# Attention phase: when and in which order the vector engine multiplies the head outputs by the gate, and where it waits for the scalar engine's squares

A Trainium2 kernel in raw Bass, reviewed for correctness before it was run.

## The reference

~~~python
import numpy as np
import jax
import jax.numpy as jnp
def _softmax(x, axis=-1):
    return jax.nn.softmax(x, axis=axis)
def _gelu(x):
    return jax.nn.gelu(x, approximate=True)
def _silu(x):
    return jax.nn.silu(x)
def _sigmoid(x):
    return jax.nn.sigmoid(x)
def _layernorm(x, axis=-1, eps=1e-05):
    m = jnp.mean(x, axis=axis, keepdims=True)
    v = jnp.var(x, axis=axis, keepdims=True)
    return (x - m) / jnp.sqrt(v + eps)
def _scatter_add(tgt, idx, src, axis=0):
    return tgt.at[idx].add(src)
def _segment_sum(src, seg, n):
    return jax.ops.segment_sum(src, seg, n)
kernel_name = 'mk_decoder_postln_d1_seqx_r4_291969'
def setup_inputs(seed: int=0):
    np.random.seed(seed)
    _w = jnp.asarray
    def _rec_inputs():
        import jax
        import jax.numpy as jnp
        _rk = jax.random.key(seed)
        x = 7.22e-05 + 1 * jax.random.normal(jax.random.fold_in(_rk, 1), (4, 512, 512), jnp.float32)
        _lenS = 512 - jax.random.randint(jax.random.fold_in(_rk, 7), (4,), 0, max(1, 512 // 4) + 1, jnp.int32)
        _lenS2 = 512 - jax.random.randint(jax.random.fold_in(_rk, 8), (4,), 0, max(1, 512 // 4) + 1, jnp.int32)
        _ctx_512P = jax.random.normal(jax.random.fold_in(_rk, 11), (4, 16, 128), jnp.float32)
        _ctx_512c = jax.random.dirichlet(jax.random.fold_in(_rk, 511), 0.3 * jnp.ones((16,), jnp.float32), (4, 512))
        _ctx_512t = jnp.einsum('bsk,bkd->bsd', _ctx_512c, _ctx_512P)
        _ctx_512t = _ctx_512t * jax.lax.rsqrt(jnp.mean(jnp.square(_ctx_512t)) + 1e-12) * 0.953939
        ctx_512 = -0.000514642 + 1.00011 * (_ctx_512t + 0.3 * jax.random.normal(jax.random.fold_in(_rk, 611), (4, 512, 128), jnp.float32))
        return (x, ctx_512)
    x, ctx_512 = _rec_inputs()
    def _L0_attn_setup():
        import jax, jax.numpy as jnp
        import numpy as np
        B, T, D = (1, 512, 512)
        H, DK, DV, M = (16, 64, 128, 64)
        KEY_DIM, VALUE_DIM = (H * DK, H * DV)
        EPS = 1e-05
        CLAMP_MIN, CLAMP_MAX = (-32.0, 32.0)
        XAVIER_GAIN = 2.0 ** (-2.5)
        def _chunk_abc(q, k, v, s):
            scale = q.shape[-1] ** (-0.5)
            z = jax.lax.cumlogsumexp(s, axis=2)
            g = jnp.exp(jnp.concatenate([z[:, :, :1], z[:, :, :-1]], axis=2) - z)
            p = jnp.exp(s - z)
            tfirst = lambda x: jnp.moveaxis(x, 2, 0)
            qT, kT, vT, pT, gT = map(tfirst, (q * scale, k, v, p, g))
            b, h = (q.shape[0], q.shape[1])
            hk0 = jnp.zeros((b, h, q.shape[-1], s.shape[-1]), q.dtype)
            def step_k(hk, x):
                q_t, k_t, p_t, g_t = x
                hk = hk * g_t[:, :, None, :] + k_t[..., None] * p_t[:, :, None, :]
                return (hk, jnp.einsum('bhk,bhkm->bhm', q_t, hk))
            _, okT = jax.lax.scan(step_k, hk0, (qT, kT, pT, gT))
            pvT = jax.nn.softmax(okT, axis=-1)
            hv0 = jnp.zeros((b, h, s.shape[-1], v.shape[-1]), q.dtype)
            def step_v(hv, x):
                pv_t, v_t, p_t, g_t = x
                hv = hv * g_t[..., None] + p_t[..., None] * v_t[:, :, None, :]
                return (hv, jnp.einsum('bhm,bhmv->bhv', pv_t, hv))
            _, ovT = jax.lax.scan(step_v, hv0, (pvT, vT, pT, gT))
            return jnp.moveaxis(ovT, 0, 2)
        key = jax.random.key(seed)
        ks = jax.random.split(key, 8)
        def w(k, fan_in, fan_out):
            std = XAVIER_GAIN * np.sqrt(2.0 / (fan_in + fan_out))
            return jax.random.normal(k, (fan_in, fan_out), jnp.float32) * std
        return {'hidden_states': jax.random.normal(ks[0], (B, T, D), jnp.float32), 'Wq': w(ks[1], D, KEY_DIM), 'Wk': w(ks[2], D, KEY_DIM), 'Wv': w(ks[3], D, VALUE_DIM), 'Wg': w(ks[4], D, VALUE_DIM), 'Ws': w(ks[5], D, H * M), 'Wo': w(ks[6], VALUE_DIM, D), 'g_norm_weight': jnp.ones((DV,), jnp.float32)}
    _L0_attn_all = _L0_attn_setup()
    _L0_attn_in = {k: v for k, v in _L0_attn_all.items() if k in ('Wq', 'Wk', 'Wv', 'Wg', 'Ws', 'Wo', 'g_norm_weight')}
    del _L0_attn_all
    def _L0_xattn_setup():
        import jax, jax.numpy as jnp
        import numpy as np
        B, S, E = (2, 512, 512)
        QH, KVH = (32, 8)
        D = E // QH
        G = QH // KVH
        DROPOUT = 1.0
        key = jax.random.key(seed)
        k1, k2, k3 = jax.random.split(key, 3)
        q = jax.random.normal(k1, (B, S, E), dtype=jnp.float32)
        k = jax.random.normal(k2, (B, S, E // G), dtype=jnp.float32)
        v = jax.random.normal(k3, (B, S, E // G), dtype=jnp.float32)
        return {'q': q, 'k': k, 'v': v}
    _L0_xattn_all = _L0_xattn_setup()
    _L0_xattn_in = {k: v for k, v in _L0_xattn_all.items() if k in ()}
    del _L0_xattn_all
    def _L0_ffn_setup():
        import jax, jax.numpy as jnp
        import numpy as np
        HIDDEN = 512
        INTER = 1408
        B, S = (2, 512)
        def _ternary(key, shape):
            return jax.random.randint(key, shape, -1, 2).astype(jnp.float32)
        key = jax.random.key(seed)
        ks = jax.random.split(key, 7)
        x = jax.random.normal(ks[0], (B, S, HIDDEN), dtype=jnp.float32)
        gate_w = _ternary(ks[1], (INTER, HIDDEN))
        up_w = _ternary(ks[2], (INTER, HIDDEN))
        down_w = _ternary(ks[3], (HIDDEN, INTER))
        gate_s = jax.random.uniform(ks[4], (INTER,), minval=0.01, maxval=0.1, dtype=jnp.float32)
        up_s = jax.random.uniform(ks[5], (INTER,), minval=0.01, maxval=0.1, dtype=jnp.float32)
        down_s = jax.random.uniform(ks[6], (HIDDEN,), minval=0.01, maxval=0.1, dtype=jnp.float32)
        return {'x': x, 'gate_w': gate_w, 'up_w': up_w, 'down_w': down_w, 'gate_s': gate_s, 'up_s': up_s, 'down_s': down_s}
    _L0_ffn_all = _L0_ffn_setup()
    _L0_ffn_in = {k: v for k, v in _L0_ffn_all.items() if k in ('gate_w', 'up_w', 'down_w', 'gate_s', 'up_s', 'down_s')}
    del _L0_ffn_all
    return {'x': x, 'ctx_512': ctx_512, 'L0_attn_Wq': _L0_attn_in['Wq'], 'L0_attn_Wk': _L0_attn_in['Wk'], 'L0_attn_Wv': _L0_attn_in['Wv'], 'L0_attn_Wg': _L0_attn_in['Wg'], 'L0_attn_Ws': _L0_attn_in['Ws'], 'L0_attn_Wo': _L0_attn_in['Wo'], 'L0_attn_g_norm_weight': _L0_attn_in['g_norm_weight'], 'L0_ffn_gate_w': _L0_ffn_in['gate_w'], 'L0_ffn_up_w': _L0_ffn_in['up_w'], 'L0_ffn_down_w': _L0_ffn_in['down_w'], 'L0_ffn_gate_s': _L0_ffn_in['gate_s'], 'L0_ffn_up_s': _L0_ffn_in['up_s'], 'L0_ffn_down_s': _L0_ffn_in['down_s']}
def reference(x, ctx_512, L0_attn_Wq, L0_attn_Wk, L0_attn_Wv, L0_attn_Wg, L0_attn_Ws, L0_attn_Wo, L0_attn_g_norm_weight, L0_ffn_gate_w, L0_ffn_up_w, L0_ffn_down_w, L0_ffn_gate_s, L0_ffn_up_s, L0_ffn_down_s):
    import jax
    import jax.numpy as jnp
    def _L0_attn_ref(hidden_states, Wq, Wk, Wv, Wg, Ws, Wo, g_norm_weight):
        import jax, jax.numpy as jnp
        import numpy as np
        B, T, D = (1, 512, 512)
        H, DK, DV, M = (16, 64, 128, 64)
        KEY_DIM, VALUE_DIM = (H * DK, H * DV)
        EPS = 1e-05
        CLAMP_MIN, CLAMP_MAX = (-32.0, 32.0)
        XAVIER_GAIN = 2.0 ** (-2.5)
        def _chunk_abc(q, k, v, s):
            scale = q.shape[-1] ** (-0.5)
            z = jax.lax.cumlogsumexp(s, axis=2)
            g = jnp.exp(jnp.concatenate([z[:, :, :1], z[:, :, :-1]], axis=2) - z)
            p = jnp.exp(s - z)
            tfirst = lambda x: jnp.moveaxis(x, 2, 0)
            qT, kT, vT, pT, gT = map(tfirst, (q * scale, k, v, p, g))
            b, h = (q.shape[0], q.shape[1])
            hk0 = jnp.zeros((b, h, q.shape[-1], s.shape[-1]), q.dtype)
            def step_k(hk, x):
                q_t, k_t, p_t, g_t = x
                hk = hk * g_t[:, :, None, :] + k_t[..., None] * p_t[:, :, None, :]
                return (hk, jnp.einsum('bhk,bhkm->bhm', q_t, hk))
            _, okT = jax.lax.scan(step_k, hk0, (qT, kT, pT, gT))
            pvT = jax.nn.softmax(okT, axis=-1)
            hv0 = jnp.zeros((b, h, s.shape[-1], v.shape[-1]), q.dtype)
            def step_v(hv, x):
                pv_t, v_t, p_t, g_t = x
                hv = hv * g_t[..., None] + p_t[..., None] * v_t[:, :, None, :]
                return (hv, jnp.einsum('bhm,bhmv->bhv', pv_t, hv))
            _, ovT = jax.lax.scan(step_v, hv0, (pvT, vT, pT, gT))
            return jnp.moveaxis(ovT, 0, 2)
        b, t, _ = hidden_states.shape
        to_heads = lambda x, d: jnp.transpose(x.reshape(b, t, H, d), (0, 2, 1, 3))
        q = to_heads(hidden_states @ Wq, DK)
        k = to_heads(hidden_states @ Wk, DK)
        v = to_heads(hidden_states @ Wv, DV)
        s = jnp.clip(to_heads(hidden_states @ Ws, M), CLAMP_MIN, CLAMP_MAX)
        o = jnp.transpose(_chunk_abc(q, k, v, s), (0, 2, 1, 3))
        g = (hidden_states @ Wg).reshape(b, t, H, DV)
        o = o * jax.lax.rsqrt(jnp.mean(jnp.square(o), axis=-1, keepdims=True) + EPS) * g_norm_weight
        o = o * (g * jax.nn.sigmoid(g))
        return o.reshape(b, t, VALUE_DIM) @ Wo
    def _L0_xattn_ref(q, k, v):
        import jax, jax.numpy as jnp
        import numpy as np
        B, S, E = (2, 512, 512)
        QH, KVH = (32, 8)
        D = E // QH
        G = QH // KVH
        DROPOUT = 1.0
        b, s, _ = q.shape
        qh = q.reshape(b, s, KVH, G, D).transpose(0, 2, 3, 1, 4)
        kh = k.reshape(b, s, KVH, D).transpose(0, 2, 1, 3)
        vh = v.reshape(b, s, KVH, D).transpose(0, 2, 1, 3)
        scale = 1.0 / jnp.sqrt(jnp.float32(D))
        scores = jnp.einsum('bkgsd,bktd->bkgst', qh, kh) * scale
        attn = jax.nn.softmax(scores, axis=-1) / DROPOUT
        out = jnp.einsum('bkgst,bktd->bkgsd', attn, vh)
        return out.transpose(0, 3, 1, 2, 4).reshape(b, s, E)
    def _L0_ffn_ref(x, gate_w, up_w, down_w, gate_s, up_s, down_s):
        import jax, jax.numpy as jnp
        import numpy as np
        HIDDEN = 512
        INTER = 1408
        B, S = (2, 512)
        def _ternary(key, shape):
            return jax.random.randint(key, shape, -1, 2).astype(jnp.float32)
        b, s, h = x.shape
        xf = x.reshape(b * s, h)
        g = jnp.einsum('th,ih->ti', xf, gate_w) * gate_s
        u = jnp.einsum('th,ih->ti', xf, up_w) * up_s
        hdn = jax.nn.silu(g) * u
        out = jnp.einsum('ti,hi->th', hdn, down_w) * down_s
        return out.reshape(b, s, -1)
    x = _layernorm(x + _L0_attn_ref(x, L0_attn_Wq, L0_attn_Wk, L0_attn_Wv, L0_attn_Wg, L0_attn_Ws, L0_attn_Wo, L0_attn_g_norm_weight), axis=-1)
    x = _layernorm(x + _L0_xattn_ref(x, ctx_512, ctx_512), axis=-1)
    x = _layernorm(x + _L0_ffn_ref(x, L0_ffn_gate_w, L0_ffn_up_w, L0_ffn_down_w, L0_ffn_gate_s, L0_ffn_up_s, L0_ffn_down_s), axis=-1)
    return x
_drawn_inputs = setup_inputs
def setup_inputs(seed=0):
    import zlib
    import numpy as np
    out = dict(_drawn_inputs(seed))
    spreads = {'L0_attn_g_norm_weight': (1.0, 0.6)}
    factors = {'L0_attn_Wq': 8.0,
     'L0_attn_Wk': 8.0,
     'L0_attn_Wv': 3.925,
     'L0_attn_Wg': 3.9,
     'L0_attn_Ws': 8.0,
     'L0_attn_Wo': 3.909}
    for name, (base, spread) in spreads.items():
        noise = np.random.default_rng([zlib.crc32(name.encode()), seed]).standard_normal(out[name].shape)
        drawn = base * np.exp(spread * noise) if base else spread * noise
        out[name] = jnp.asarray(drawn.astype(out[name].dtype))
    for name, factor in factors.items():
        out[name] = (out[name] * factor).astype(out[name].dtype)
    return out
~~~

## The kernel before

This version passed the check below.

Parts that the change does not touch are left out, as marked.

~~~python
import concourse.bass as bass
from concourse import mybir
from contextlib import ExitStack
F32 = mybir.dt.float32
F32R = mybir.dt.float32r
ALU = mybir.AluOpType
ACT = mybir.ActivationFunctionType
AX = mybir.AxisListType
P = 128
B = 4
T = 512
D = 512
KT = D // P
TT = T // P
NTT = B * TT
EPS = 1e-5
PAIRS = 8
DK = 64
DV = 128
NSTEP = PAIRS * B
QK_SCALE = DK ** -0.5
CLAMP = 32.0
PROJ = 7
S, VG, Q, K = 0, 1, 5, 6
CHUNKS = [[(0, 0, 0)], [(3, 0, 3 * P), (1, P, P)], [(2, 0, 2 * P)]]
CHUNK_AT = [0, 512, 1024]
CHUNK_LEN = [512, 512, 256]
CHUNK_MASK = [1, 0, 1]
KEY_AT = [0, 512 + P, 1024, 512]
CAUSAL = 1280
QH = 32
KVH = 8
DH = 16
X_SCALE = DH ** -0.5
ROWS = 64
TILES = 5
MAXROW = 3 * DH
UNITS = B * 4
INTER = 1408
IC = INTER // P
# ... lines 41 to 49 left out
class Norm:
    def __init__(self, ctx, nc, name, acc, slots):
        self.nc, self.acc = nc, acc
        self.stats = ctx.enter_context(nc.sbuf_tensor(name + "_stats", [P, slots, TT, 6], F32))
        self.mv = ctx.enter_context(nc.sbuf_tensor(name + "_mv", [P, slots, TT, 2], F32))
        self.rstd = ctx.enter_context(nc.sbuf_tensor(name + "_rstd", [P, slots, TT], F32))
        self.eps = ctx.enter_context(nc.sbuf_tensor(name + "_eps", [P, TT], F32))
        self.minus_half = ctx.enter_context(nc.sbuf_tensor(name + "_minus_half", [P, TT], F32))
        self.const_ready = ctx.enter_context(nc.semaphore(name + "_const"))
        self.stats_ready = ctx.enter_context(nc.semaphore(name + "_stats_ready"))
        self.mv_ready = ctx.enter_context(nc.semaphore(name + "_mv_ready"))
        self.var_ready = ctx.enter_context(nc.semaphore(name + "_var_ready"))
        self.rstd_ready = ctx.enter_context(nc.semaphore(name + "_rstd_ready"))
        self.done = ctx.enter_context(nc.semaphore(name + "_done"))
# ... lines 64 to 92 left out
def phase_attention(nc, x, Wq, Wk, Wv, Wg, Ws, Wo, gw, acc, ident, norm):
    with ExitStack() as ctx:
        def sb(name, shape, dt=F32):
            return ctx.enter_context(nc.sbuf_tensor("a_" + name, shape, dt))
        def sem(name):
            return ctx.enter_context(nc.semaphore("a_" + name))
# ... lines 99 to 140 left out
        ps = ctx.enter_context(nc.psum_tensor("a_ps", [P, 8, 512], F32))
# ... lines 142 to 146 left out
        HALF = [slice(0, DK), slice(DK, P)]
        def x_bank(b, k):
            return (ch + ob)[k] if b == 0 else ch[k % 2]
        first_x_in = [sem(f"first_x_in{half}") for half in range(2)]
        x_in = [sem(f"x_in{b}") for b in range(B)]
        gw_in = sem("gw_in")
# ... lines 153 to 178 left out
        pvT_done = sem("pvT_done")
        o_done = sem("o_done")
        e_done = sem("e_done")
        left_hi_ready = sem("left_hi_ready")
# ... lines 183 to 188 left out
        pv_ready = sem("pv_ready")
        sq_done = sem("sq_done")
        e_ready = sem("e_ready")
        left_ready = sem("left_ready")
# ... lines 193 to 212 left out
        FAC = 5
# ... lines 214 to 238 left out
        def _(sp):
            load_s(sp, 0)
            for half in range(2):
                sp.dma_start(acc[:, 2 * half:2 * half + 2, :],
                             x[0, 2 * P * half:2 * P * (half + 1)].rearrange("(t p) d -> p t d", p=P))\
                    .then_inc(first_x_in[half], 16)
            load_vgqk(sp, 0)
            for b in range(1, B):
# ... lines 247 to 257 left out
        def _(pool):
# ... lines 259 to 298 left out
            def factor(n):
                wait(pool, sq_done, 2 * n + 2)
                wait(pool, rs_ready, n + 1)
                nc.gpsimd.tensor_tensor(f1[:, :], rs[:, :], rs[:, :], ALU.mult).then_inc(fac, 1)
# ... lines 303 to 345 left out
        def _(pe):
# ... lines 347 to 438 left out
            def values(n, j):
# ... lines 440 to 447 left out
                for t in range(1, TT):
                    for h in range(2):
                        mm = pe.matmul(ob[h][:, t * P:(t + 1) * P], wT[HALF[h], t * P:(t + 1) * P],
                                       state[HALF[h], t - 1, :], start=False, stop=True, skip_group_check=True)
                mm.then_inc(o_done, 1)
            def transpose_e(m):
                pe.wait_ge(eT_ready, m + 1)
# ... lines 455 to 472 left out
                next_project(VG + 1)
                pe.wait_ge(okn_ready, n + 1)
                transpose4(tb, [okn[:, t * P:(t + 1) * P] for t in range(TT)]).then_inc(ok_done, 1)
                if at(n, 0) or at(n, 1):
                    transpose_x(n + 2)
                if not first:
                    project_out(n, p if j else p - 1)
                pe.wait_ge(pv_ready, n + 1)
                transpose4(okb, [pv[:, 2 * t:2 * t + 2, :].rearrange("p h m -> p (h m)") for t in range(TT)])\
                    .then_inc(pvT_done, 1)
                states(n, j)
                next_project(VG + 2, VG + 3)
                pe.wait_ge(left_ready, 2 * n + 2)
                pe.wait_ge(right_ready, 2 * n + 2)
                if at(n, 0) or at(n, 1):
                    pe.wait_ge(xlo_ready, (n + 3) * KT)
                diagonals(n)
                next_project(Q, K)
                if not last:
                    transpose_e(n + 1)
                values(n, j)
            pe.wait_ge(const_ready, 1)
            for half in range(2):
                pe.wait_ge(first_x_in[half], 16)
                for k in range(KT):
                    for t in (2 * half, 2 * half + 1):
                        mm = pe.transpose(x_bank(0, k)[:, t * P:(t + 1) * P], acc[:, t, k * P:(k + 1) * P], ident[:, :])
                    if half:
                        mm.then_inc(xt_done, 1)
            pe.wait_ge(xlo_ready, KT)
            for i in range(PROJ):
                project(0, i, 0, 0)
                if i == VG:
                    transpose_x(1)
            transpose_e(0)
            pe.wait_ge(xlo_ready, 2 * KT)
            each_pair(pe, step)
            out_rows(NSTEP)
            project_out(NSTEP, PAIRS - 1)
        @block.scalar
        def _(act):
            def high_x(b):
                for k in range(KT):
                    act.wait_ge(xt_done, b * KT + k + 1)
                    nc.scalar.copy(xT_hi[:, k, b * T:(b + 1) * T], x_bank(b, k)).then_inc(xhi_ready, 1)
            def high_left(src):
                nc.scalar.copy(left_hi[:, :], src).then_inc(left_hi_ready, 1)
            def high_right(src):
                nc.scalar.copy(right_hi[:, :], src).then_inc(right_hi_ready, 1)
            def copy_proj(m, i, b):
                act.wait_ge(proj_done, PROJ * m + i + 1)
                bank = pj[(b + i) % 2]
                if i == Q:
                    high_right(bank)
                elif i == K:
                    high_left(bank)
                elif i == S:
                    act.wait_ge(clip_done, m + 1)
                    nc.scalar.activation(eT[:, :], eT[:, :], ACT.Exp).then_inc(eT_ready, 1)
                else:
                    nc.scalar.copy(v[:, b % 2, i - VG, :], bank[:, 0:2 * DV]).then_inc(v_ready, 1)
                    wait(act, og_ready, 2 * (m - 1))
                    nc.scalar.activation(gate[:, b % 2, i - VG, :], bank[:, 2 * DV:4 * DV], ACT.Tanh,
                                         scale=0.5).then_inc(tanh_ready, 1)
            def copy_chunks(n):
                act.wait_ge(chunk_done, 3 * n + 1)
                nc.scalar.copy(causal[:, 0, 0:T], ch[0]).then_inc(chunk_act, 1)
                act.wait_ge(chunk_done, 3 * n + 2)
                nc.scalar.copy(causal[:, 0, CHUNK_AT[1]:CHUNK_AT[1] + T], okb).then_inc(chunk_act, 1)
            def copy_oT(n):
                for h in range(2):
                    wait(act, oT_done, 2 * (n - 1) + h + 1)
                    nc.scalar.activation(oT_hi[:, h, :], ob[h], ACT.Copy,
                                         scale=gw_half[:, 0:1]).then_inc(oThi_ready, 1)
            def copy_e(m):
                act.wait_ge(e_done, m + 1)
                nc.scalar.copy(e[:, :, :].rearrange("p i c -> p (i c)"), tb).then_inc(e_ready, 1)
            def step(n, p, j, first, last):
                b1 = (j + 1) % B
                def next_proj(*groups):
                    for i in groups:
                        if not last:
                            copy_proj(n + 1, i, b1)
                copy_chunks(n)
                act.wait_ge(chunk_done, 3 * n + 3)
                high_left(eT[:, :])
                next_proj(S, VG)
                if not first:
                    copy_oT(n)
                next_proj(VG + 1)
                act.wait_ge(sub_ready, n + 1)
                nc.scalar.activation(pv, pv, ACT.Exp, scale=QK_SCALE).then_inc(pv_ready, 1)
                if at(n, 0) or at(n, 1):
                    high_x(n + 2)
                act.wait_ge(wT_ready, n + 1)
                high_right(wT)
                next_proj(VG + 2, VG + 3)
                act.wait_ge(diag_done, n + 1)
                next_proj(Q, K)
                if not last:
                    copy_e(n + 1)
                for half in range(2):
                    act.wait_ge(o_done, n + 1)
                    for t in range(TT):
                        g = 2 * t + half
                        sq = nc.scalar.activation(squares[:, g, 0:DV], ob[half][:, t * P:(t + 1) * P], ACT.Square,
                                                  scale=DV ** -0.5, accum_out=ss[:, g:g + 1])
                    sq.then_inc(sq_done, 1)
            high_x(0)
            for i in range(PROJ):
                copy_proj(0, i, 0)
                if i == VG:
                    high_x(1)
            copy_e(0)
            act.wait_ge(gw_ready, 1)
            each_pair(act, step)
            copy_oT(NSTEP)
        @block.vector
        def _(dve):
            def low_x(b):
                for k in range(KT):
                    dve.wait_ge(xhi_ready, b * KT + k + 1)
                    nc.vector.tensor_tensor(xT_lo[:, k, b * T:(b + 1) * T], x_bank(b, k),
                                            xT_hi[:, k, b * T:(b + 1) * T].bitcast(F32), ALU.subtract)\
                        .then_inc(xlo_ready, 1)
            def low_left(src, turn):
                dve.wait_ge(left_hi_ready, turn + 1)
                nc.vector.tensor_tensor(left_lo[:, :], src, left_hi[:, :].bitcast(F32), ALU.subtract)\
                    .then_inc(left_ready, 1)
            def low_right(src, turn):
                dve.wait_ge(right_hi_ready, turn + 1)
                nc.vector.tensor_tensor(right_lo[:, :], src, right_hi[:, :].bitcast(F32), ALU.subtract)\
                    .then_inc(right_ready, 1)
            def clip(m, b):
                dve.wait_ge(proj_done, PROJ * m + 1)
                nc.vector.tensor_scalar(eT[:, :], pj[b % 2], CLAMP, -CLAMP, ALU.min, ALU.max).then_inc(clip_done, 1)
            def gating(m, i, b):
                dve.wait_ge(tanh_ready, 4 * m + i)
                nc.vector.scalar_tensor_tensor(out=gate[:, b % 2, i - VG, :], in0=gate[:, b % 2, i - VG, :],
                                               scalar=1.0, in1=pj[(b + i) % 2][:, 2 * DV:4 * DV], op0=ALU.add,
                                               op1=ALU.mult).then_inc(gate_ready, 1)
            def inverse_z(m):
                dve.wait_ge(eT_ready, m + 1)
                nc.vector.tensor_tensor_scan(rz[:, :], eT[:, :], eT[:, :], 0.0, ALU.add, ALU.bypass)\
                    .then_inc(scan_done, 1)
                dve.wait_ge(scan_done, m + 1)
                nc.vector.reciprocal(rz[:, 0:T // 2], rz[:, 0:T // 2]).then_inc(rz_ready, 1)
            def inverse_z_rest():
                nc.vector.reciprocal(rz[:, T // 2:T], rz[:, T // 2:T]).then_inc(rz_ready, 1)
            def mask_chunks(n):
                for c, h, bank in ((0, 1, ch[1]), (1, 1, tb), (2, 0, ch[0]), (2, 1, ch[1])):
                    dve.wait_ge(chunk_done, 3 * n + c + 1)
                    blocks = CHUNK_LEN[c] // P
                    nc.vector.tensor_tensor(causal[:, h, CHUNK_AT[c]:CHUNK_AT[c] + CHUNK_LEN[c]],
                                            bank[:, 0:CHUNK_LEN[c]],
                                            mask[:, CHUNK_MASK[c]:CHUNK_MASK[c] + blocks, :].rearrange("p a t -> p (a t)"),
                                            ALU.mult).then_inc(chunk_dve, 1)
            def mask_diagonal_blocks(n):
                dve.wait_ge(diag_done, n + 1)
                for h in range(2):
                    masked_h = nc.vector.tensor_tensor(causal[:, h, 0:T].rearrange("p (i t) -> p i t", t=P),
                                                       ch[h].rearrange("p (i t) -> p i t", t=P),
                                                       mask[:, 0:1, :].broadcast_to([P, TT, P]), ALU.mult)
                masked_h.then_inc(diag_masked, 1)
            def running_states(n):
                dve.wait_ge(states_done, n + 1)
                nc.vector.tensor_copy(state[:, 0, :], tb[:, 0:DV]).then_inc(state_ready, 1)
                for i in range(1, TT - 1):
                    dve.wait_ge(state_ready, 3 * n + i)
                    nc.vector.tensor_tensor(state[:, i, :], state[:, i - 1, :], tb[:, i * DV:(i + 1) * DV], ALU.add)\
                        .then_inc(state_ready, 1)
            def low_oT(n):
                for h in range(2):
                    wait(dve, oThi_ready, 2 * (n - 1) + h + 1)
                    nc.vector.scalar_tensor_tensor(out=oT_lo[:, h, :], in0=ob[h],
                                                   scalar=gw_half[:, 0:1], in1=oT_hi[:, h, :].bitcast(F32),
                                                   op0=ALU.mult, op1=ALU.subtract).then_inc(oTlo_ready, 1)
            def add_out(n, b):
                for t in range(TT):
                    wait(dve, wo_done, 4 * (n - 1) + t + 1)
                    a = acc[:, TT * b + t, :]
                    nc.vector.tensor_tensor(a, a, ob[t % 2], ALU.add).then_inc(added, 1)
            def statistics(n, b):
                dve.wait_ge(added, 4 * n)
                norm.statistics(b, b)
                dve.wait_ge(norm.stats_ready, b + 1)
                norm.aggregate(b)
            def step(n, p, j, first, last):
                b1 = (j + 1) % B
                norm_now = at(p, PAIRS - 1) and j > 0
                mask_chunks(n)
                low_left(eT[:, :], 2 * n + 1)
                if not last:
                    dve.wait_ge(left_ready, 2 * n + 2)
                    clip(n + 1, b1)
                inverse_z_rest()
                if not last:
                    gating(n + 1, VG, b1)
                dve.wait_ge(okT_done, n + 1)
                dve.wait_ge(rz_ready, 2 * n + 2)
                nc.vector.tensor_tensor(okn, okb, rz[:, :], ALU.mult).then_inc(okn_ready, 1)
                if not first:
                    low_oT(n)
                if not last:
                    gating(n + 1, VG + 1, b1)
                dve.wait_ge(ok_done, n + 1)
                scores = tb.rearrange("p (g m) -> p g m", m=DK)
                nc.vector.tensor_reduce(mx[:, :], scores, AX.X, ALU.max).then_inc(mx_ready, 1)
                dve.wait_ge(mx_ready, n + 1)
                nc.vector.tensor_tensor(pv, scores,
                                        mx[:, :].rearrange("p (g o) -> p g o", o=1).broadcast_to([P, 2 * TT, DK]),
                                        ALU.subtract).then_inc(sub_ready, 1)
                if at(n, 0) or at(n, 1):
                    low_x(n + 2)
                dve.wait_ge(pv_ready, n + 1)
                nc.vector.tensor_reduce(rowsum[:, :], pv, AX.X, ALU.add).then_inc(sum_ready, 1)
                if not first:
                    add_out(n, (j - 1) % B)
                dve.wait_ge(pvT_done, n + 1)
                nc.vector.tensor_tensor(wT, okb, rz[:, :], ALU.mult).then_inc(wT_ready, 1)
                dve.wait_ge(sum_ready, n + 1)
                nc.vector.reciprocal(rs[:, :], rowsum[:, :]).then_inc(rs_ready, 1)
                dve.wait_ge(wT_ready, n + 1)
                low_right(wT, 2 * n + 1)
                running_states(n)
                if norm_now:
                    statistics(n, j - 1)
                if not last:
                    gating(n + 1, VG + 2, b1)
                    gating(n + 1, VG + 3, b1)
                mask_diagonal_blocks(n)
                if norm_now:
                    norm.apply(dve, j - 1, j - 1, j - 1)
                if not last:
                    inverse_z(n + 1)
                    low_right(pj[(b1 + Q) % 2], 2 * n + 2)
                    low_left(pj[(b1 + K) % 2], 2 * n + 2)
                for half in range(2):
                    dve.wait_ge(sq_done, 2 * n + half + 1)
                    nc.vector.tensor_tensor(og[:, :, :].rearrange("p (t h) c -> p t h c", h=2)[:, :, half, :],
                                            ob[half].rearrange("p (t c) -> p t c", c=DV),
                                            gate[:, j % 2, :, half * DV:(half + 1) * DV], ALU.mult).then_inc(og_ready, 1)
            low_x(0)
            dve.wait_ge(vg_hi_ready, 1)
            nc.vector.tensor_tensor(vg_lo[:, :, :], vg_raw, vg_hi[:, :, :].bitcast(F32), ALU.subtract)\
                .then_inc(vg_ready, 1)
            clip(0, 0)
            for i in range(4):
                gating(0, VG + i, 0)
                if i == 0:
                    low_x(1)
            low_right(pj[Q % 2], 0)
            low_left(pj[K % 2], 0)
            inverse_z(0)
            dve.wait_ge(const_ready, 3)
            each_pair(dve, step)
            low_oT(NSTEP)
            add_out(NSTEP, B - 1)
def phase_cross(nc, ctx_in, acc, ident, norm):
    with ExitStack() as ctx:
        def sb(name, shape, dt=F32):
            return ctx.enter_context(nc.sbuf_tensor("x_" + name, shape, dt))
        def sem(name):
            return ctx.enter_context(nc.semaphore("x_" + name))
        xrows = sb("xrows", [P, 2, TT, P])
        krows = sb("krows", [P, 2, TT, 2 * DH])
        cv = sb("cv", [P, 4, TT, 2, 32])
        xq = sb("xq", [P, 2, TT, 8, ROWS])
        kn = sb("kn", [P, 2, TT, 2, ROWS])
        qs = sb("qs", [P, 4, 4, T], F32R)
        ks = sb("ks", [P, 4, 2, T], F32R)
        prob = sb("prob", [P, 4, 2, T])
        nm = sb("nm", [P, 2, TT, 2, 4])
        mhl = sb("mhl", [P, 2, TT, 2, 2, 4])
        mT = sb("mT", [16, 2, T])
        avs = sb("avs", [P, 2, T])
        rec = sb("rec", [P, 2, TT, 4])
        avn = sb("avn", [P, 2, TT, 4, DH])
        zero = sb("zero", [P, 1, 1, 1])
        ps = ctx.enter_context(nc.psum_tensor("x_ps", [P, 8, 512], F32))
        mxb = [ps[:, 0, :], ps[:, 1, :], ps[:, 2, :]]
        exb = [ps[:, 3, :], ps[:, 4, :], ps[:, 5, :]]
        avb = ps[:, 6, :]
        trb = ps[:, 7, :]
        HALF = [slice(0, ROWS), slice(ROWS, P)]
        rows_in = [sem(f"rows_in{i}") for i in range(2)]
        keys_in = [sem(f"keys_in{i}") for i in range(2)]
        cleared = sem("cleared")
        const_ready = sem("const_ready")
        values_ready = sem("values_ready")
        first_hi = sem("first_hi")
        first_ready = sem("first_ready")
        ops_hi = sem("ops_hi")
        ops_ready = sem("ops_ready")
        opsT_done = sem("opsT_done")
        opsT_ready = sem("opsT_ready")
        max_done = sem("max_done")
        max_read = sem("max_read")
        mhi_ready = sem("mhi_ready")
        mhl_ready = sem("mhl_ready")
        mT_done = sem("mT_done")
        mT_ready = sem("mT_ready")
        mrow_in = sem("mrow_in")
        score_done = [sem(f"score_done{par}") for par in range(2)]
        exp_done = [sem(f"exp_done{par}") for par in range(2)]
        av_done = sem("av_done")
        avs_ready = sem("avs_ready")
        avT_done = sem("avT_done")
        rec_ready = sem("rec_ready")
        avn_ready = sem("avn_ready")
        added = sem("added")
        block = ctx.enter_context(nc.Block())
        EARLY = 6
        def operand_bank(u, i):
            return ps[:, 7 - i, :] if isinstance(u, int) and u == 0 else trb
        def max_turns(first, q, s):
            if first and q == 0 and s < 8:
                catch_up = 8 - EARLY
                return [(1, 2 * s + EARLY), (1, 2 * s + EARLY + 1)] if s < catch_up else [(1, s + 8)]
            return [(1, s + 8)] if s < 8 else [(2, s - 8)]
        def max_bank(u, q, i, par):
            if isinstance(u, int) and u == 0:
                return ps[:, (2 * i + par) % 6, :]
            return mxb[(32 * q + 2 * i + par) % 3]
        def score_bank(q, s, par):
            return exb[(32 * q + 2 * s + 1 - par) % 3]
        def each_batch(eng, body):
            body(0, True, False)
            with eng.Fori(1, B - 1) as b:
                body(b, False, False)
            body(B - 1, False, True)
        @block.sync
        def _(sp):
            def put_max_rows(u, q):
                sp.wait_ge(mT_ready, u + 1)
                for par in range(2):
                    for part in range(2):
                        row = ROWS * par + MAXROW + part
                        sp.dma_start(qs[row:row + 1, q, :, :].bitcast(F32),
                                     mT[8 * par + 4 * part:8 * par + 4 * part + 4, q % 2, :]).then_inc(mrow_in, 16)
            def get_rows(u, b, q):
                wait(sp, ops_ready, u - 1)
                wait(sp, values_ready, u - 1)
                if not (isinstance(u, int) and u < 3):
                    sp.dma_start(xrows[:, q % 2, :, :], acc[:, bass.ds(b * TT, TT), P * q:P * (q + 1)])\
                        .then_inc(rows_in[q % 2], 16)
                sp.dma_start(krows[:, q % 2, :, :], keys[:, bass.ds(b * TT, TT), 2 * DH * q:2 * DH * (q + 1)])\
                    .then_inc(keys_in[q % 2], 16)
            keys = ctx_in.rearrange("b (t p) d -> p (b t) d", p=P)
            for q in range(4):
                get_rows(q, 0, q)
            put_max_rows(0, 0)
            def body(b, first, last):
                for q in range(4):
                    if not (last and q == 3):
                        put_max_rows(b * 4 + q + 1, (q + 1) % 4)
                    if not last:
                        get_rows(b * 4 + q + 4, b + 1, q)
                if first:
                    sp.wait_ge(norm.done, TT * B)
            each_batch(sp, body)
        @block.gpsimd
        def _(pool):
            nc.gpsimd.memset(zero[:, :, :, :], 0.0).then_inc(cleared, 1)
            for buf in range(2):
                nc.gpsimd.memset(xq[:, buf, :, :, MAXROW:ROWS].rearrange("p t h r -> p (t h) r"), 0.0)\
                    .then_inc(cleared, 1)
                nc.gpsimd.memset(kn[:, buf, :, :, MAXROW + 2:ROWS].rearrange("p t g r -> p (t g) r"), 0.0)\
                    .then_inc(cleared, 1)
                nc.gpsimd.memset(kn[:, buf, :, :, MAXROW:MAXROW + 2].rearrange("p t g r -> p (t g) r"), 1.0)\
                    .then_inc(cleared, 1)
            pool.wait_ge(cleared, 7)
            def plus_zero(out, in_):
                return nc.gpsimd.tensor_tensor(out, in_, zero[:, :, :, :].broadcast_to(in_.shape), ALU.add)
            def rounded(out, in_):
                return plus_zero(out.bitcast(F32R), in_)
            def operands(u, b, q):
                wait(pool, opsT_done, TILES * (u - 1))
                pool.wait_ge(keys_in[q % 2], 16 * (2 * b + q // 2 + 1))
                if isinstance(u, int) and u < 3:
                    rows = acc[:, 0:TT, P * q:P * (q + 1)]
                else:
                    pool.wait_ge(rows_in[q % 2], 16 * (2 * b + q // 2 + 1 - (2 - q % 2)))
                    rows = xrows[:, q % 2]
                rows = rows.rearrange("p t (h c) -> p t h c", c=DH)
                x = xq[:, q % 2]
                split_rows = not (isinstance(u, int) and u == 0)
                keys = krows[:, q % 2].rearrange("p t (h c) -> p t h c", c=DH)
                k = kn[:, q % 2]
                if split_rows:
                    rounded(x[:, :, :, 0:DH], rows)
                    rounded(x[:, :, :, DH:2 * DH], rows)
                rounded(k[:, :, :, 0:DH], keys)
                rounded(k[:, :, :, 2 * DH:3 * DH], keys).then_inc(ops_hi, 1)
                pool.wait_ge(ops_hi, u + 1)
                if split_rows:
                    nc.gpsimd.tensor_tensor(x[:, :, :, 2 * DH:3 * DH].bitcast(F32R), rows, x[:, :, :, 0:DH],
                                            ALU.subtract)
                nc.gpsimd.tensor_tensor(k[:, :, :, DH:2 * DH].bitcast(F32R), keys, k[:, :, :, 0:DH], ALU.subtract)\
                    .then_inc(ops_ready, 1)
                wait(pool, av_done, 8 * (u - 3))
                plus_zero(cv[:, q, :, :, 0:DH], keys).then_inc(values_ready, 1)
            def split_max(u, q):
                pool.wait_ge(max_read, 32 * (u + 1))
                wait(pool, mT_done, u - 1)
                m = mhl[:, q % 2]
                rounded(m[:, :, :, 0, :], nm[:, q % 2]).then_inc(mhi_ready, 1)
                pool.wait_ge(mhi_ready, u + 1)
                nc.gpsimd.tensor_tensor(m[:, :, :, 1, :].bitcast(F32R), nm[:, q % 2], m[:, :, :, 0, :], ALU.subtract)\
                    .then_inc(mhl_ready, 1)
            for q in range(3):
                if q == 1:
                    nc.gpsimd.memset(cv[:, :, :, :, DH + 1:32].rearrange("p q t g c -> p (q t g) c"), 0.0)\
                        .then_inc(const_ready, 1)
                    nc.gpsimd.memset(cv[:, :, :, :, DH:DH + 1].rearrange("p q t g c -> p (q t g) c"), 1.0)\
                        .then_inc(const_ready, 1)
                operands(q, 0, q)
            split_max(0, 0)
            def body(b, first, last):
                for q in range(4):
                    u = b * 4 + q
                    if not (last and q == 3):
                        split_max(u + 1, (q + 1) % 4)
                    if not (last and q >= 1):
                        operands(u + 3, b if q == 0 else b + 1, (q + 3) % 4)
                    if q == 0 and not first:
                        norm.inverse_deviation(pool, 0, B + b - 1)
                    if q == 1 and first:
                        norm.inverse_deviation(pool, B - 1, B - 1)
            each_batch(pool, body)
        @block.tensor
        def _(pe):
            def transpose_operands(u, q, i):
                if i == 0:
                    pe.wait_ge(ops_ready, u + 1)
                for t in range(TT):
                    src = kn[:, q % 2, t, :, :] if i == 0 else xq[:, q % 2, t, 2 * (i - 1):2 * i, :]
                    src = src.rearrange("p h r -> p (h r)")
                    mm = pe.transpose(operand_bank(u, i)[:, t * P:(t + 1) * P], src, ident[:, :])
# ... lines 912 to 1145 left out
def phase_ffn(nc, gate_w, up_w, down_w, gate_s, up_s, down_s, out, acc, ident, norm):
    with ExitStack() as ctx:
        def sb(name, shape, dt=F32):
            return ctx.enter_context(nc.sbuf_tensor("f_" + name, shape, dt))
        def sem(name):
            return ctx.enter_context(nc.semaphore("f_" + name))
# ... lines 1152 to 1163 left out
        ds = sb("ds", [P, KT])
        half = sb("half", [P, IC])
        now = sb("now", [P, 2])
        h = sb("h", [P, 2, T])
        h_hi = sb("h_hi", [P, 2, T], F32R)
        h_lo = sb("h_lo", [P, 2, T], F32R)
        ps = ctx.enter_context(nc.psum_tensor("f_ps", [P, 8, 512], F32))
# ... lines 1171 to 1210 left out
        def _(sp):
# ... lines 1212 to 1226 left out
            for b in range(B):
                for half in range(2):
                    sp.wait_ge(norm.done, TT * (2 * B + b) + 2 * half + 2)
                    tiles = slice(TT * b + 2 * half, TT * b + 2 * half + 2)
                    sp.dma_start(out[b, 2 * P * half:2 * P * (half + 1)].rearrange("(t p) d -> p t d", p=P),
                                 acc[:, tiles, :]).then_inc(stored, 16)
            sp.wait_ge(stored, 2 * 16 * B)
        @block.gpsimd
        def _(pool):
            nc.gpsimd.memset(half[:, :], 0.5).then_inc(half_ready, 1)
            def scale_down(c):
                pool.wait_ge(raw_down_in, 16 * (c + 1))
# ... lines 1239 to 1249 left out
            pool.wait_ge(scales_in, 32)
            nc.gpsimd.tensor_tensor(gs_half[:, :], gs_half[:, :], half[:, :], ALU.mult).then_inc(scales_ready, 1)
            pool.wait_ge(scales_ready, 1)
            nc.gpsimd.tensor_tensor(both[:, :], gs_half[:, :], us[:, :], ALU.mult).then_inc(scales_ready, 1)
# ... lines 1254 to 1454 left out
def decoder_layer(nc, x, ctx_in, Wq, Wk, Wv, Wg, Ws, Wo, gw, gate_w, up_w, down_w, gate_s, up_s, down_s, out):
    with ExitStack() as ctx:
        acc = ctx.enter_context(nc.sbuf_tensor("acc", [P, NTT, D], F32))
        ident = ctx.enter_context(nc.sbuf_tensor("ident", [P, P], F32))
# ... lines 1459 to 1462 left out
_INS = ['x', 'ctx_512', 'L0_attn_Wq', 'L0_attn_Wk', 'L0_attn_Wv', 'L0_attn_Wg', 'L0_attn_Ws', 'L0_attn_Wo',
        'L0_attn_g_norm_weight', 'L0_ffn_gate_w', 'L0_ffn_up_w', 'L0_ffn_down_w', 'L0_ffn_gate_s', 'L0_ffn_up_s',
        'L0_ffn_down_s']
_OUTS = [((4, 512, 512), 'float32')]
def kernel(**inputs):
# ... lines 1468 to 1473 left out
    for name in _INS:
        a = _np.ascontiguousarray(inputs[name])
        arrays[f"in_{name}_dram"] = a
        args.append(nc.dram_tensor(f"in_{name}_dram", a.shape, _mybir.dt.from_np(a.dtype), kind="ExternalInput").ap())
    for i, (shape, dtype) in enumerate(_OUTS):
        dt = _mybir.dt.from_np(_np.dtype(dtype))
        args.append(nc.dram_tensor(f"out_{i}_dram", shape, dt, kind="ExternalOutput").ap())
# ... lines 1481 to 1484 left out
~~~

## The change

At the end of each attention step the scalar engine squares the two head outputs for the RMS norm, and the vector engine multiplies the same outputs by the gate. The change lets the vector engine start as soon as the tensor engine reports `o_done`, instead of after each half's squares. It takes the halves in the order 1, 0, so that the two engines begin on different PSUM banks. The wait on `sq_done` moves to the next step, just before `okn` is written, where the vector engine still needs the squares to be finished.

~~~diff
--- before.py
+++ after.py
@@ -669,8 +669,9 @@
                 if not last:
                     gating(n + 1, VG, b1)
                 dve.wait_ge(okT_done, n + 1)
                 dve.wait_ge(rz_ready, 2 * n + 2)
+                wait(dve, sq_done, 2 * n)
                 nc.vector.tensor_tensor(okn, okb, rz[:, :], ALU.mult).then_inc(okn_ready, 1)
                 if not first:
                     low_oT(n)
                 if not last:
@@ -706,10 +707,10 @@
                 if not last:
                     inverse_z(n + 1)
                     low_right(pj[(b1 + Q) % 2], 2 * n + 2)
                     low_left(pj[(b1 + K) % 2], 2 * n + 2)
-                for half in range(2):
-                    dve.wait_ge(sq_done, 2 * n + half + 1)
+                dve.wait_ge(o_done, n + 1)
+                for half in (1, 0):
                     nc.vector.tensor_tensor(og[:, :, :].rearrange("p (t h) c -> p t h c", h=2)[:, :, half, :],
                                             ob[half].rearrange("p (t c) -> p t c", c=DV),
                                             gate[:, j % 2, :, half * DV:(half + 1) * DV], ALU.mult).then_inc(og_ready, 1)
             low_x(0)
~~~

## The check

The check is the build for the chip, then a run in the instruction-level simulator with its race detector on. The run must end, and the outputs must be finite and agree with the reference within bounds. The ways it can end:

A. it passes
B. a data race: two accesses to the same memory (SBUF, PSUM or DRAM) that nothing orders, a PSUM bank conflict among them
C. a semaphore race: a wait that different increments can meet, or an increment or clear that is not ordered with a wait and can change what the wait sees
D. deadlock or hang: instructions wait on each other for ever, whether the build finds the cycle, the simulator stops, or the run times out
E. NaN or inf turns up in an output or on the way
F. wrong values: finite, but they differ from the reference by more than the check allows
G. a read of memory that was never written or still holds another tile's data, or an access out of bounds
H. the build refuses the kernel: no space, an operand or instruction that the hardware rules do not allow, or a check of the builder such as low-precision accumulation
I. the chip stops the program with an error

## The review, before the run

**Least trusted place: reads of `ob[0]` and `ob[1]` at the end of a step.**
- The tensor engine writes both banks in `values` and raises `o_done` once, after the last matmul. Both readers now wait for the same event.
- ScalarE runs `act.wait_ge(o_done, n + 1)`, then four Square activations on `ob[0]` and four on `ob[1]`.
- VectorE runs `dve.wait_ge(o_done, n + 1)`, then one 512-column multiply on `ob[1]` and one on `ob[0]`.
- After `o_done` no semaphore passes between the two engines until `wait(dve, sq_done, 2 * n)` in the next step.
- The old `dve.wait_ge(sq_done, 2 * n + half + 1)` was not a data dependence of `og`, since `og` reads only `ob` and `gate`. It kept VectorE off a bank until ScalarE had left it.

The Trainium skill's page "PSUM — Partial Sum Buffer" counts two engines on one bank and quadrant as a collision, ScalarE read against VectorE read included. Each `ob[h]` is a 512-column fp32 slice, which is one whole bank, and both engines use all 128 partitions.

**Does the reversed order keep them apart?** It does so only at the start.
- With the skill's cycle tables, one VectorE multiply costs about (120 + 512) / 0.96 ≈ 660 ns.
- Four 128-column ScalarE squares cost about 4 × (172 + 128) / 1.2 ≈ 1000 ns, before the accumulator output.
- From a common start, VectorE turns to `ob[0]` near 660 ns while ScalarE is still on it.
- If VectorE arrives late, after `inverse_z`, `low_right` and `low_left`, its read of `ob[1]` can meet ScalarE's second half.
- No order of the halves replaces a semaphore. A detector that works by ordering also sees two unordered pairs.

The rest of the visible phase orders ScalarE and VectorE on each shared bank: `gating` after `tanh_ready`, `low_x` after `xhi_ready`, `low_oT` after `oThi_ready`. `copy_chunks` and the first masks use different banks.

**Order of `og_ready`.** Each step still adds 2, so `wait(act, og_ready, 2 * (m - 1))` for reuse of `gate` keeps its meaning. The first increment now stands for half 1. A consumer in the omitted lines that waits for `2 * n + 1` to use half 0 would race. One that waits for `2 * n + 2` is safe.

**Reuse of `ob` by the tensor engine.** `og_ready` no longer implies that the squares are finished. However, the factor chain on GpSimd starts with `wait(pool, sq_done, 2 * n + 2)`. Transposes of the scaled `og` should inherit that order, though the omitted lines must confirm it.

**Reuse of the squares scratch.** `squares` appears to share storage with the `okn`/`pv`/`wT` work area. At step n, `wait(dve, sq_done, 2 * n)` covers all squares of step n-1 before `okn` is written. Earlier VectorE writes of the step go to `causal`, `left_lo`, `eT`, `rz` and `gate`. An alias with one of those would be a second hazard, but none is visible.

**Semaphore counts.** `sq_done` rises by 2 per step from ScalarE alone and is only waited on with growing targets. `o_done` rises by 1 per step. No semaphore race shows.

**Deadlock.** VectorE waits for `o_done`, which needs `diag_masked` and the transposed `e`. Both come from work issued before the new wait. The squares of step n-1 need only `o_done`, so the moved wait is satisfiable.

**Values, shapes and build.** The multiply's operands and strides are unchanged. It has one PSUM tensor input. `og` is overwritten only after `low_oT` of the same step has seen the previous one consumed. Numerics are identical if no collision is modelled.

The main way to pass is a detector that ignores two reads of one bank.

Chances: A 0.21, B 0.73, C 0.01, D 0.01, E 0.005, F 0.02, G 0.005, H 0.005, I 0.005.

Forecast: B

## The result

The version failed with a data race.

~~~text
PsumBankConflict: PSUM bank conflict (core 0): Activation READ(a_ps) and the earlier DVE READ(a_ps) both use PSUM bank 6, partitions 0-31, and nothing orders them: the earlier instruction is DVE instruction #51 and engine Activation is only synchronized with DVE instructions through #45. Two engines may not access one 2048-byte PSUM bank within the same 32-partition quadrant at the same time, reads included and whether or not their bytes overlap (here partitions 0-127 on DVE and 0-127 on Activation): the bank is one single-ported RAM per partition and the hardware does not arbitrate. On trn2 the NEFF runs to completion and NRT reports TRAINIUM_NC_ERROR_TYPE_PSUM_COLLISION (NRT_EXEC_COMPLETED_WITH_ERR, code 1004), a colliding read can return corrupted data and a colliding Activation or DVE write is mostly dropped; measured for every pairing of a PE write, an Activation read or write and a DVE read or write in one block, clean across quadrants and across banks. Order the two with a semaphore wait, or put them on different banks. (neuron-cc's scheduler fences such pairs, in a pass concourse does not run; Tile serializes the accesses to each PSUM bank.)
Prior Instruction I-4424 : DVE TensorTensor out=[dt.float32@a_og_set:[[1024, 128], [256, 4], [1, 128]]] in=[dt.float32@a_ps_set+3072:[[4096, 128], [1, 512]], dt.float32@a_gate_set:[[2048, 128], [256, 4], [1, 128]]] op=AluOpType.mult  update:S[a_og_ready]++1
Current Instruction I-3631 : ACT Activation wait:S[a_o_done]>=1 out=[dt.bfloat16@a_flat_set:[[2048, 128], [1, 128]], dt.float32@a_ss_set:[[8, 128], [1, 1]]] in=[dt.float32@a_ps_set+3072:[[4096, 128], [1, 128]], 0, 0.08838834764831845, 0] func=ActivationFunctionType.Square 
~~~

## The repair

A later version passed the same check. Against the failing version:

~~~diff
--- before.py
+++ after.py
@@ -565,20 +565,22 @@
                 if at(n, 0) or at(n, 1):
                     high_x(n + 2)
                 act.wait_ge(wT_ready, n + 1)
                 high_right(wT)
                 next_proj(VG + 2, VG + 3)
                 act.wait_ge(diag_done, n + 1)
                 next_proj(Q, K)
                 if not last:
                     copy_e(n + 1)
+                act.wait_ge(o_done, n + 1)
                 for half in range(2):
-                    act.wait_ge(o_done, n + 1)
+                    if half:
+                        act.wait_ge(og_ready, 2 * n + 1)
                     for t in range(TT):
                         g = 2 * t + half
                         sq = nc.scalar.activation(squares[:, g, 0:DV], ob[half][:, t * P:(t + 1) * P], ACT.Square,
                                                   scale=DV ** -0.5, accum_out=ss[:, g:g + 1])
                     sq.then_inc(sq_done, 1)
             high_x(0)
             for i in range(PROJ):
                 copy_proj(0, i, 0)
                 if i == VG:
@@ -702,20 +704,23 @@
                     gating(n + 1, VG + 2, b1)
                     gating(n + 1, VG + 3, b1)
                 mask_diagonal_blocks(n)
                 if norm_now:
                     norm.apply(dve, j - 1, j - 1, j - 1)
                 if not last:
                     inverse_z(n + 1)
                     low_right(pj[(b1 + Q) % 2], 2 * n + 2)
                     low_left(pj[(b1 + K) % 2], 2 * n + 2)
-                dve.wait_ge(o_done, n + 1)
                 for half in (1, 0):
+                    if half:
+                        dve.wait_ge(o_done, n + 1)
+                    else:
+                        dve.wait_ge(sq_done, 2 * n + 1)
                     nc.vector.tensor_tensor(og[:, :, :].rearrange("p (t h) c -> p t h c", h=2)[:, :, half, :],
                                             ob[half].rearrange("p (t c) -> p t c", c=DV),
                                             gate[:, j % 2, :, half * DV:(half + 1) * DV], ALU.mult).then_inc(og_ready, 1)
             low_x(0)
             dve.wait_ge(vg_hi_ready, 1)
             nc.vector.tensor_tensor(vg_lo[:, :, :], vg_raw, vg_hi[:, :, :].bitcast(F32), ALU.subtract)\
                 .then_inc(vg_ready, 1)
             clip(0, 0)
             for i in range(4):
~~~

## Which parts matter

Each of these was run through the same check:

- only the part of the repair at lines 574 to 575 (from `for half in range(2):`) of the failing version: failed with a data race, as before
- only the part of the repair at lines 711 to 713 (from `dve.wait_ge(o_done, n + 1)`) of the failing version: failed with a data race, as before

## Why

**The lines at fault.** The change replaced `dve.wait_ge(sq_done, 2 * n + half + 1)` with a single `dve.wait_ge(o_done, n + 1)` ahead of `for half in (1, 0):`. ScalarE's squares wait for the same `o_done`. From then on both engines read `ob[0]` and `ob[1]`, and neither waits directly for the other in the rest of that step. In the next step VectorE first waits for ScalarE on `left_hi_ready`, in `low_left(eT[:, :], 2 * n + 1)`, and only later at `wait(dve, sq_done, 2 * n)`.

**Reading the message.** Both operands start at `a_ps_set+3072`. A bank holds 512 fp32 columns, and 3072 / 512 = 6, which is the bank 6 that the message names.
- The Activation waits for `S[a_o_done]>=1`, so n + 1 = 1 and this is step 0. It reads 128 columns from the start of the bank and writes offset 0 of `a_ss_set`. That makes it g = 0, the first Square of half 0.
- The DVE instruction reads all 512 columns and starts at offset 0 of `a_og_set` and `a_gate_set`. That is half 0, which comes second in the order 1, 0. It also belongs to step 0, because a multiply of a later step comes after `wait(dve, sq_done, 2 * n)`, which needs squares that were not yet done.

So `ob[0]` is bank 6. VectorE's second multiply came before ScalarE's first square in the checked run. The message says that Activation is synchronized with DVE only through #45, while the multiply is #51. The order of the halves made the engines start on different banks in the code, but nothing held VectorE back when it went on to `ob[0]`.

The same gap exists on `ob[1]`, between VectorE's first multiply and ScalarE's second group of squares. The message stops at the first pair, but the partial runs fit this.

**The repair.** It makes the engines exchange banks through semaphores.
- ScalarE waits for `act.wait_ge(og_ready, 2 * n + 1)` before the squares of half 1. `og_ready` rises by 2 per step and half 1 is multiplied first, so 2n + 1 means that VectorE has finished with `ob[1]`.
- VectorE waits for `dve.wait_ge(sq_done, 2 * n + 1)` before the multiply of half 0. `sq_done` rises by 2 per step and half 0 is squared first, so 2n + 1 means that ScalarE has finished with `ob[0]`.

Each wait orders one bank. With only the ScalarE part, `ob[0]` stays unordered. With only the VectorE part, `ob[1]` stays unordered. Each part alone still failed with a data race, so both are needed. The bank named in those two runs is not printed, so the match of part to bank comes from the code.

There is no cycle. In code order, ScalarE's squares of half 0 and VectorE's multiply of half 1 come first, and each needs only `o_done`. The cross waits come after them.

This is a cure, since real completion semaphores now separate the accesses. The engines can still work at the same time on different banks.

**Lines with no part in it.** Moving `act.wait_ge(o_done, n + 1)` out of the loop only drops a second wait on the same value. The move of VectorE's `o_done` wait under `if half:` keeps it before the first multiply. The order (1, 0) is kept, so it was not itself the fault. The added `wait(dve, sq_done, 2 * n)` also stays. It comes a step too late to order these reads.

**Not settled.** The evidence does not show whether the two reads overlapped in simulated time. It also does not show what shares the storage of `a_flat_set`, which the squares write: the lines that say so are left out.

## On a chip

Yes, if the two reads overlap in time. The Trainium skill's page "PSUM — Partial Sum Buffer" states that ScalarE and VectorE reads of one bank and quadrant collide, that the run then ends with status 1004, and that colliding readers mostly get wrong data; the tool message gives the same status and says that a colliding read can return corrupted data. How often this kernel would overlap on a chip is not shown.

## The review in hindsight

The forecast was right, and the cause was the one reported. The deciding step was "After `o_done` no semaphore passes between the two engines until `wait(dve, sq_done, 2 * n)` in the next step", joined with the rule that reads against reads count. The quoted sentence misses some waits: in the next step VectorE waits for ScalarE's `left_hi_ready` in `low_left`, and in every step but the last for its `tanh_ready` in `gating`, before it reaches `wait(dve, sq_done, 2 * n)`. Those waits also come after both multiplies, so the conclusion holds. It also saw that there are "two unordered pairs", which the two partial runs support: one added wait was not enough.

Another flaw lies in the timing. "It does so only at the start" was worked out from a common start and then from a late VectorE. The pair in the message has ScalarE behind: VectorE's second multiply is listed before ScalarE's first square. A late ScalarE was not considered, although `copy_e(n + 1)` and its wait stand in front of the squares. In that case VectorE can already be on `ob[0]` when ScalarE begins there. The verdict did not depend on it, since the review also argued from the missing order alone.

## What to carry to other kernels

When a change removes a wait that carries no data, ask whether it kept two engines off one PSUM bank and quadrant, since two reads of one bank and quadrant by ScalarE and VectorE also need an order. Starting two engines on different banks orders nothing once they exchange banks. Check for each exchanged bank that the engine that comes second is made to wait for the first: here two banks took two waits, and either one alone still raced. Reordering the iterations can also change what a count of a semaphore raised in them stands for, so work out every such count again.
